# A change to a kernel

A Trainium2 kernel in raw Bass. Each change is traced through the code before it is run; then its result is given, and at the end why.

## The inputs

From the reference program:

~~~python
kernel_name = 'mk_gnn_resnorm_d1_gnn_r64_d28176'
_drawn_inputs = setup_inputs
def setup_inputs(seed: int=0):
    np.random.seed(seed)
    _w = jnp.asarray
    def _rec_inputs():
        import jax
        import jax.numpy as jnp
        _gk = jax.random.key(seed)
        x = -0.000202 + 1 * jax.random.normal(jax.random.fold_in(_gk, 1), (100000, 64), jnp.float32)
        src = jax.random.randint(jax.random.fold_in(_gk, 2), (50000,), 0, 100000, jnp.int32)
        dst = jnp.minimum((100000 * jax.random.uniform(jax.random.fold_in(_gk, 3), (50000,)) ** 2.0).astype(jnp.int32), 99999)
        _o = jnp.argsort(dst, stable=True)
        src = src[_o]
        dst = dst[_o]
        edge_attr_16 = -5.3897e-05 + 0.999841 * jax.random.normal(jax.random.fold_in(_gk, 12), (50000, 16), jnp.float32)
        return (x, src, dst, edge_attr_16)
    x, src, dst, edge_attr_16 = _rec_inputs()
    def _L0_gnn_setup():
        import jax, jax.numpy as jnp
        import numpy as np
        N_NODES = 100000
        N_EDGES = 25000
        D_IN = 64
        D_OUT = 64
        D_EDGE = 16
        NEG_SLOPE = 0.01
        LN_EPS = 1e-05
        key = jax.random.key(seed)
        ks = jax.random.split(key, 8)
        x = jax.random.normal(ks[0], (N_NODES, D_IN), dtype=jnp.float32)
        edge_attr = jax.random.normal(ks[1], (N_EDGES, D_EDGE), dtype=jnp.float32)
        W1 = jax.random.normal(ks[2], (D_OUT, D_IN + D_EDGE), dtype=jnp.float32) * 0.1
        W2 = jax.random.normal(ks[3], (D_OUT, D_IN), dtype=jnp.float32) * 0.1
        att_l = jax.random.normal(ks[4], (D_OUT,), dtype=jnp.float32) * 0.1
        att_r = jax.random.normal(ks[5], (D_IN,), dtype=jnp.float32) * 0.1
        bias = jnp.zeros((D_OUT,), dtype=jnp.float32)
        ln_gamma = jnp.ones((D_OUT,), dtype=jnp.float32)
        ln_beta = jnp.zeros((D_OUT,), dtype=jnp.float32)
        src = jax.random.randint(ks[6], (N_EDGES,), 0, N_NODES)
        dst = jax.random.randint(ks[7], (N_EDGES,), 0, N_NODES)
        return {'x': x, 'edge_attr': edge_attr, 'W1': W1, 'W2': W2, 'att_l': att_l, 'att_r': att_r, 'bias': bias, 'ln_gamma': ln_gamma, 'ln_beta': ln_beta, 'src': src, 'dst': dst}
    _L0_gnn_all = _L0_gnn_setup()
    _L0_gnn_in = {k: v for k, v in _L0_gnn_all.items() if k in ('W1', 'W2', 'att_l', 'att_r', 'bias', 'ln_gamma', 'ln_beta')}
    del _L0_gnn_all
    return {'x': x, 'src': src, 'dst': dst, 'edge_attr_16': edge_attr_16, 'L0_gnn_W1': _L0_gnn_in['W1'], 'L0_gnn_W2': _L0_gnn_in['W2'], 'L0_gnn_att_l': _L0_gnn_in['att_l'], 'L0_gnn_att_r': _L0_gnn_in['att_r'], 'L0_gnn_bias': _L0_gnn_in['bias'], 'L0_gnn_ln_gamma': _L0_gnn_in['ln_gamma'], 'L0_gnn_ln_beta': _L0_gnn_in['ln_beta']}
def setup_inputs(seed=0):
    import zlib
    import numpy as np
    out = dict(_drawn_inputs(seed))
    spreads = {'L0_gnn_bias': (0.0, 0.1), 'L0_gnn_ln_gamma': (1.0, 0.2), 'L0_gnn_ln_beta': (0.0, 0.1)}
    factors = {}
    for name, (base, spread) in spreads.items():
        noise = np.random.default_rng([zlib.crc32(name.encode()), seed]).standard_normal(out[name].shape)
        drawn = base * np.exp(spread * noise) if base else spread * noise
        out[name] = jnp.asarray(drawn.astype(out[name].dtype))
    for name, factor in factors.items():
        out[name] = (out[name] * factor).astype(out[name].dtype)
    return out
~~~

## The kernel

This version passes the check below.

~~~python
import concourse.bass as bass
from concourse import mybir
from contextlib import ExitStack
def gnn_resnorm(nc, x, src, dst, edge_attr, W1, W2, att_l, att_r, bias, gamma, beta, out):
    f32, i32 = mybir.dt.float32, mybir.dt.int32
    ALU, ACT, AX = mybir.AluOpType, mybir.ActivationFunctionType, mybir.AxisListType.X
    P = 128
    NODES, D = x.shape
    EDGES, DE = edge_attr.shape
    GC = 14
    GROUPS = 28
    COLS = GC * GROUPS
    FULLP = EDGES // COLS
    REST = EDGES - FULLP * COLS
    assert FULLP == P - 1 and 0 < REST <= COLS
    J = 28
    BLOCKS = GROUPS
    LASTN = NODES - (BLOCKS - 1) * P * J
    LJ = 32
    LP = LASTN // LJ
    assert LP * LJ == LASTN and LP <= P
    JM = max(J, LJ)
    H = GC // 2
    E1 = D + 1
    EPS, SLOPE = 1e-5, 0.01
    BIG = 1e30
    FAR = 1 << 20
    CH = 2000
    CHUNKS = EDGES // CH
    assert CHUNKS * CH == EDGES
    WORDS = 2 + DE
    ranked = nc.dram_tensor("ranked_edges", (EDGES, WORDS), i32).ap()
    spill = nc.dram_tensor("xdst_rows", (P, COLS * D), f32).ap()
    run_sums = nc.dram_tensor("run_sums", (P * GROUPS, (D + 1) * GC), f32).ap()
    def dense(t, b, last):
        if last:
            return t[(BLOCKS - 1) * P * J:NODES, :].rearrange("(p j) f -> p j f", p=LP)
        return t[bass.ds(b * (P * J), P * J), :].rearrange("(p j) f -> p j f", p=P)
    def group(t, g, n=GC):
        return t[:, bass.ds(g * n, n)]
    ctx = ExitStack()
    with ctx:
        def sb(name, shape, dt=f32):
            return ctx.enter_context(nc.sbuf_tensor(name, shape, dt))
        def sem(name):
            return ctx.enter_context(nc.semaphore(name))
        def pair(name):
            return [sem(f"{name}{b}") for b in range(2)]
        ident = sb("ident", [P, P])
        ones = sb("ones", [P, P])
        eps = sb("eps", [P, 1])
        reach = sb("reach", [P, P])
        far = sb("far", [P, P])
        w1 = sb("w1", [D, D + DE])
        w2 = sb("w2", [D, 2 * D])
        w1d = sb("w1d", [D, 2 * D])
        centre = sb("centre", [D, D])
        al = sb("al", [D, 1])
        alrep = sb("alrep", [D, P])
        rows = sb("rows", [P, 4, D])
        arow, brow, grow, erow = (rows[:, k, :] for k in range(4))
        vrow = sb("vrow", [P, D + DE])
        wc = sb("wc", [P, E1])
        brep = sb("brep", [P, H, E1])
        crow = sb("crow", [P, D])
        sc = sb("sc", [P, 8])
        srci = sb("srci", [P, COLS], i32)
        dsti = sb("dsti", [P, COLS], i32)
        dstg = sb("dstg", [P, COLS], i32)
        nxti = sb("nxti", [P, 1], i32)
        dstf = sb("dstf", [P, COLS])
        nxtf = sb("nxtf", [P, 1])
        ea = sb("ea", [P, COLS])
        fmax = sb("fmax", [P, COLS + 1])
        s1 = sb("s1", [P, COLS])
        pen = sb("pen", [P, COLS + 1])
        same = sb("same", [P, COLS + 1])
        isfirst = sb("isfirst", [P, COLS])
        firstrow = sb("firstrow", [P, 4], i32)
        scat = sb("scat", [P, COLS], i32)
        xt = sb("xt", [P, GROUPS, E1, GC])
        idx = [sb(f"idx{b}", [P, 2, GC], i32) for b in range(2)]
        xs = [sb(f"xs{b}", [P, GC, D]) for b in range(2)]
        xd = [sb(f"xd{b}", [P, GC, D]) for b in range(2)]
        xsT = [sb(f"xsT{b}", [P, H, P]) for b in range(2)]
        xin = [sb(f"xin{b}", [P, JM, D]) for b in range(2)]
        yb = [sb(f"yb{b}", [P, JM, D]) for b in range(2)]
        flag = sb("flag", [P, 2])
        flagi = sb("flagi", [P, 1], i32)
        numbers = sb("numbers", [P, 4, GC], i32)
        rec = sb("rec", [P, GC, WORDS], i32)
        reci = sb("reci", [P, GC], i32)
        work = sb("work", [P, GC, D])
        sq = sb("sq", [P, JM, D])
        sq2 = sb("sq2", [P, 2 * GC, D])
        st = sb("st", [P, 4, JM])
        st2 = [sb(f"st2{b}", [P, 4, GC]) for b in range(2)]
        score = sb("score", [P, GC])
        shift = sb("shift", [P, GC])
        down = [sb(f"down{b}", [P, 2, GC]) for b in range(2)]
        decay = sb("decay", [P, E1, GC])
        prev = sb("prev", [P, E1])
        ends = sb("ends", [P, 2, P])
        brought = sb("brought", [P, 1])
        pull = ends[:, 0, :]
        carry = sb("carry", [P, E1])
        own = sb("own", [P, E1])
        pick = sb("pick", [P, GC])
        few = sb("few", [P, 8])
        zero = sb("zero", [P, 1])
        psT = [ctx.enter_context(nc.psum_tensor(f"psT{b}", [P, 2, 512], f32)) for b in range(2)]
        psX = [ctx.enter_context(nc.psum_tensor(f"psX{b}", [P, 2, 512], f32)) for b in range(2)]
        s_const = sem("s_const")
        s_ones = sem("s_ones")
        s_pads = sem("s_pads")
        s_load = sem("s_load")
        s_bad = sem("s_bad")
        s_badp = sem("s_badp")
        s_flag = sem("s_flag")
        s_iota = sem("s_iota")
        s_row = sem("s_row")
        s_rowu = sem("s_rowu")
        s_rank = sem("s_rank")
        s_rec = sem("s_rec")
        s_rsc = sem("s_rsc")
        s_again = sem("s_again")
        s_edge = sem("s_edge")
        s_attr = sem("s_attr")
        s_alrep = sem("s_alrep")
        s_wps = sem("s_wps")
        s_wsb = sem("s_wsb")
        s_idx = pair("s_idx")
        s_gs = pair("s_gs")
        s_gd = pair("s_gd")
        s_tr = pair("s_tr")
        s_tc = pair("s_tc")
        s_xm = pair("s_xm")
        s_xc = pair("s_xc")
        s_er = pair("s_er")
        s_sp = pair("s_sp")
        s_xin = pair("s_xin")
        s_xu = pair("s_xu")
        s_yc = pair("s_yc")
        s_sq = pair("s_sq")
        s_y = pair("s_y")
        s_st = pair("s_st")
        s_var = pair("s_var")
        s_dev = pair("s_dev")
        s_bv = sem("s_bv")
        s_bd = sem("s_bd")
        s_v = sem("s_v")
        s_dn = pair("s_dn")
        s_w = pair("s_w")
        s_dc = pair("s_dc")
        s_ends = sem("s_ends")
        s_endp = sem("s_endp")
        s_farr = sem("s_farr")
        s_dia = sem("s_dia")
        s_spr = sem("s_spr")
        s_pl = sem("s_pl")
        s_ple = sem("s_ple")
        s_rch = sem("s_rch")
        s_cps = sem("s_cps")
        s_fc = sem("s_fc")
        s_fe = sem("s_fe")
        s_re = pair("s_re")
        s_all = sem("s_all")
        s_asq = pair("s_asq")
        s_b = pair("s_b")
        s_bsq = pair("s_bsq")
        s_av = pair("s_av")
        s_dump = sem("s_dump")
        s_fxd = sem("s_fxd")
        s_fown = sem("s_fown")
        s_fvar = sem("s_fvar")
        s_fdev = sem("s_fdev")
        s_fz = sem("s_fz")
        s_fsc = sem("s_fsc")
        s_ad = pair("s_ad")
        s_bvar = pair("s_bvar")
        s_bdev = pair("s_bdev")
        s_bi = pair("s_bi")
        s_z = [sem(f"s_z{q}") for q in range(4)]
        s_sc = [sem(f"s_sc{q}") for q in range(4)]
        attr = xt[:, :, :, :].rearrange("p g f c -> p (g f c)")[:, 0:COLS * DE].rearrange("p (c f) -> p c f", f=DE)
        STEPS_OF_ROUND = 32
        rooms = xt[:, :, :, :].rearrange("p g f c -> p (g f c)")[:, COLS * DE:COLS * DE + 5 * CH].rearrange(
            "p (k n) -> p k n", n=CH)
        rowi, place_i = rooms[:, 0, :].bitcast(i32), rooms[:, 3, :].bitcast(i32)
        rowf, place, less, tie = (rooms[:, k, :] for k in range(1, 5))
        def unsorted(eng):
            eng.wait_ge(s_flag, 1)
            return eng.If(eng.value_load(flagi[0:1, 0:1]) > 0)
        block = ctx.enter_context(nc.Block())
        class Steps:
            base, n = 0, 0
            def __call__(self, ins):
                ins.then_inc(s_v, 1)
                self.n += 1
                nc.vector.wait_ge(s_v, self.base + self.n)
        found = xin[0][:, :, :].rearrange("p j f -> p (j f)")[:, 0:E1 * GC]
        def rows_of(q):
            return yb[q % 2][:, (q // 2) * GC:(q // 2 + 1) * GC, :]
        def numbers_of(q):
            return numbers[:, q, :]
        def square_a(b):
            return sq[:, b * GC:(b + 1) * GC, :]
        def square_b(b):
            return sq2[:, b * GC:(b + 1) * GC, :]
        def back_of(q, r):
            if q < 2 and isinstance(r, int) and r == 0:
                return xs[0] if q else sq2[:, GC:2 * GC, :]
            return xd[q % 2]
        def in_turn(eng, work_, after, before=None, step=None):
            def round_of_four(r, todo=range(4), last=False):
                for q in todo:
                    if before and not (last and q == 3):
                        before((q + 1) % 4, r + (q + 1) // 4)
                    work_(q, r)
                    if q != todo[0] or q == 0:
                        after((q - 1) % 4, r + (q - 1) // 4)
            rounds = GROUPS // 4
            if before:
                before(2, 0)
            round_of_four(0, range(2, 4))
            if step:
                start, step.n = step.n, 0
            with eng.Fori(1, rounds - 1) as r:
                if step:
                    step.base = (r - 1) * STEPS_OF_ROUND + start
                round_of_four(r)
            if step:
                assert step.n == STEPS_OF_ROUND, step.n
                step.base, step.n = 0, start + (rounds - 2) * STEPS_OF_ROUND
            round_of_four(rounds - 1, last=True)
            after(3, rounds - 1)
        def wait_free(eng, s, count):
            if not (isinstance(count, int) and count == 0):
                eng.wait_ge(s, count)
        def sums_of(g):
            return xt[:, bass.ds(g, 1), :, :].rearrange("p g f c -> p c (g f)")
        def over(row, n, width=D):
            return row.unsqueeze(1).broadcast_to([row.shape[0], n, width])
        def along(cols, width=D):
            return cols.unsqueeze(2).broadcast_to([cols.shape[0], cols.shape[1], width])
        @block.sync
        def _(sp):
            def edges(to, a, s):
                with nc.allow_non_contiguous_dma(reason="sorted edges are loaded word by word"):
                    sp.dma_start(to[0:FULLP], a[0:FULLP * COLS].rearrange("(p c) ... -> p c ...", p=FULLP)
                                 ).then_inc(s, 16)
                    sp.dma_start(to[FULLP:P, 0:REST], a[FULLP * COLS:EDGES].rearrange("(p c) ... -> p c ...", p=1)
                                 ).then_inc(s, 16)
            def neighbours(a, s):
                with nc.allow_non_contiguous_dma(reason="one number for each partition"):
                    sp.dma_start(nxti[0:FULLP, :], a[COLS:EDGES:COLS, :]).then_inc(s, 16)
            sp.wait_ge(s_pads, 1)
            edges(dsti[:, :], dst, s_edge)
            neighbours(dst.unsqueeze(1), s_edge)
            edges(srci[:, :], src, s_edge)
            for b in range(2):
                sp.dma_start(xin[b][:, 0:J, :], dense(x, b, False)).then_inc(s_xin[b], 16)
            sp.dma_start(w1[:, :], W1).then_inc(s_load, 16)
            for k in range(2):
                sp.dma_start(w2[:, k * D:(k + 1) * D], W2).then_inc(s_load, 16)
                sp.dma_start(w1d[:, k * D:(k + 1) * D], W1[:, 0:D]).then_inc(s_load, 16)
            with nc.allow_non_contiguous_dma(reason="one number for each partition"):
                sp.dma_start(al[:, :], att_l.unsqueeze(1)).then_inc(s_load, 16)
            for k, row in enumerate((att_r, bias, gamma, beta)):
                sp.dma_start(rows[:, k, :], row.unsqueeze(0).broadcast_to([P, D])).then_inc(s_load, 16)
            sp.wait_ge(s_pads, 2)
            edges(attr, edge_attr, s_attr)
            with unsorted(sp):
                def chunk(k):
                    sp.dma_start(rowi, dst[bass.ds(k * CH, CH)].unsqueeze(0).broadcast_to([P, CH])).then_inc(s_row, 16)
                chunk(0)
                with sp.Fori(1, CHUNKS) as k:
                    sp.wait_ge(s_rowu, k)
                    chunk(k)
                sp.wait_ge(s_rsc, 16 * COLS)
                edges(dsti[:, :], ranked[:, 1], s_again)
                neighbours(ranked[:, 1:2], s_again)
                edges(srci[:, :], ranked[:, 0], s_again)
                edges(attr.bitcast(i32), ranked[:, 2:WORDS], s_again)
            def stores(i):
                for b in range(2):
                    g = i * 2 + b
                    sp.wait_ge(s_xu[b], i + 1)
                    sp.dma_start(xin[b][:, 0:J, :], dense(x, g + 2, False)).then_inc(s_xin[b], 16)
                    sp.wait_ge(s_y[b], i + 1)
                    sp.dma_start(dense(out, g, False), yb[b][:, 0:J, :]).then_inc(s_st[b], 16)
                    sp.wait_ge(s_er[b], i + 1)
                    sp.dma_start(group(spill, g, GC * D), xd[b][:, :, :].rearrange("p c f -> p (c f)")
                                 ).then_inc(s_sp[b], 16)
            pairs = GROUPS // 2
            with sp.Fori(0, pairs - 2) as i:
                stores(i)
            i = pairs - 2
            for b in range(2):
                sp.wait_ge(s_xu[b], i + 1)
                np_, nj = (LP, LJ) if b else (P, J)
                sp.dma_start(xin[b][0:np_, 0:nj, :], dense(x, 2 * i + b + 2, b == 1)).then_inc(s_xin[b], 16)
                sp.wait_ge(s_y[b], i + 1)
                sp.dma_start(dense(out, 2 * i + b, False), yb[b][:, 0:J, :]).then_inc(s_st[b], 16)
                sp.wait_ge(s_er[b], i + 1)
                sp.dma_start(group(spill, 2 * i + b, GC * D), xd[b][:, :, :].rearrange("p c f -> p (c f)")
                             ).then_inc(s_sp[b], 16)
            i = pairs - 1
            for b in range(2):
                np_, nj = (LP, LJ) if b else (P, J)
                sp.wait_ge(s_y[b], i + 1)
                sp.dma_start(dense(out, 2 * i + b, b == 1), yb[b][0:np_, 0:nj, :]).then_inc(s_st[b], 16)
            def back(q, r, n):
                sp.dma_start(back_of(q, r)[:, :, :].rearrange("p c f -> p (c f)"), group(spill, n, GC * D)
                             ).then_inc(s_re[q % 2], 16)
            def last_spill(b):
                sp.wait_ge(s_er[b], pairs)
                sp.dma_start(group(spill, 2 * i + b, GC * D), xd[b][:, :, :].rearrange("p c f -> p (c f)")
                             ).then_inc(s_sp[b], 16)
            def dump(n):
                flat = xt[:, :, :, :].rearrange("p g f c -> p (g f c)")
                sp.dma_start(run_sums[:, :].rearrange("(p g) w -> p (g w)", p=P)[:, bass.ds(n * (E1 * GC), 2 * E1 * GC)],
                             flat[:, bass.ds(n * (E1 * GC), 2 * E1 * GC)]).then_inc(s_dump, 16)
            sp.wait_ge(s_sp[0], 16)
            back(0, 0, 0)
            last_spill(0)
            sp.wait_ge(s_tr[0], pairs)
            sp.wait_ge(s_sp[1], 16)
            back(1, 0, 1)
            last_spill(1)
            for b in range(2):
                sp.wait_ge(s_sp[b], 16 * pairs)
                back(2 + b, 0, 2 + b)
            sp.wait_ge(s_all, 1)
            dump(0)
            dump(2)
            with sp.Fori(1, pairs - 1) as i:
                for b in range(2):
                    sp.wait_ge(s_b[b], i + 1)
                    back(b, i, i * 2 + b + 2)
                dump(i * 2 + 2)
            sp.wait_ge(s_dump, 16 * pairs)
            for b in range(2):
                sp.wait_ge(s_st[b], 16 * pairs)
        @block.gpsimd
        def _(pool):
            nc.gpsimd.memset(dsti[:, :], FAR)
            nc.gpsimd.memset(nxti[:, :], 2 * FAR)
            nc.gpsimd.memset(srci[:, :], 0).then_inc(s_pads, 1)
            nc.gpsimd.memset(ones[:, :], 1.0).then_inc(s_ones, 1)
            nc.gpsimd.memset(attr, 0.0).then_inc(s_pads, 1)
            nc.gpsimd.memset(ident[:, :], 0.0)
            nc.gpsimd.memset(eps[:, :], EPS)
            nc.gpsimd.memset(zero[:, :], 0.0)
            nc.gpsimd.iota(firstrow[:, 0:1], pattern=[[0, 1]], base=0, channel_multiplier=GROUPS)
            nc.gpsimd.memset(centre[:, :], -1.0 / D).then_inc(s_const, 1)
            pool.wait_ge(s_const, 1)
            nc.gpsimd.affine_select(out=ident[:, :], in_=ident[:, :], compare_op=ALU.not_equal, fill=1.0,
                                    base=0, pattern=[[1, P]], channel_multiplier=-1)
            nc.gpsimd.affine_select(out=reach[:, :], in_=ones[:, :], compare_op=ALU.is_gt, fill=0.0,
                                    base=0, pattern=[[1, P]], channel_multiplier=-1)
            nc.gpsimd.affine_select(out=far[:, :], in_=ones[:, :], compare_op=ALU.is_gt, fill=0.0,
                                    base=0, pattern=[[-1, P]], channel_multiplier=1)
            nc.gpsimd.affine_select(out=centre[:, :], in_=centre[:, :], compare_op=ALU.not_equal, fill=1.0 - 1.0 / D,
                                    base=0, pattern=[[1, D]], channel_multiplier=-1).then_inc(s_const, 1)
            with unsorted(pool):
                nc.gpsimd.iota(ea[:, :].bitcast(i32), pattern=[[1, COLS]], base=0, channel_multiplier=COLS)
                nc.gpsimd.iota(place_i, pattern=[[1, CH]], base=0, channel_multiplier=0).then_inc(s_iota, 1)
                pool.wait_ge(s_attr, 32)
                pool.wait_ge(s_rank, 1)
                with pool.Fori(0, GROUPS) as g:
                    now, out_ = pool.to_reg(g + 1), pool.to_reg(g * (16 * GC) + 16 * GC)
                    nc.gpsimd.tensor_copy(rec[:, :, 0], group(srci, g))
                    nc.gpsimd.tensor_copy(rec[:, :, 1], group(dsti, g))
                    nc.gpsimd.tensor_copy(rec[:, :, 2:WORDS], attr[:, bass.ds(g * GC, GC), :].bitcast(i32))
                    nc.gpsimd.tensor_copy(reci[:, :], group(scat, g)).then_inc(s_rec, 1)
                    pool.wait_ge(s_const, 1)
                    pool.wait_ge(s_rec, now)
                    for k in range(GC):
                        nc.gpsimd.indirect_dma_start(ranked[:, :], bass.IndirectOffsetOnAxis(
                            ap=reci[:, k:k + 1], axis=0), rec[:, k, :], None,
                            bounds_check=EDGES - 1, oob_is_err=False).then_inc(s_rsc, 16)
                    pool.wait_ge(s_const, 1)
                    pool.wait_ge(s_rsc, out_)
            def gathers(i):
                first = isinstance(i, int)
                before, after, spilled = (i, i + 1, i * 16) if first else (
                    i, pool.to_reg(i + 1), pool.to_reg(i * 16))
                for b in range(2):
                    pool.wait_ge(s_const, 1)
                    pool.wait_ge(s_idx[b], after)
                    wait_free(pool, s_tr[b], before)
                    for k in range(GC):
                        nc.gpsimd.indirect_dma_start(xs[b][:, k, :], None, x[:, :], bass.IndirectOffsetOnAxis(
                            ap=idx[b][:, 0, k:k + 1], axis=0)).then_inc(s_gs[b], 16)
                    pool.wait_ge(s_const, 1)
                    wait_free(pool, s_sp[b], spilled)
                    for k in range(GC):
                        nc.gpsimd.indirect_dma_start(xd[b][:, k, :], None, x[:, :], bass.IndirectOffsetOnAxis(
                            ap=idx[b][:, 1, k:k + 1], axis=0)).then_inc(s_gd[b], 16)
            gathers(0)
            with pool.Fori(1, GROUPS // 2) as i:
                gathers(i)
            for b in range(2):
                pool.wait_ge(s_st[b], 16 * (GROUPS // 2))
            nc.gpsimd.indirect_dma_start(xin[1][:, 0, :], None, x[:, :], bass.IndirectOffsetOnAxis(
                ap=dstg[:, 0:1], axis=0)).then_inc(s_fxd, 16)
            def scatters(r):
                after = r + 1 if isinstance(r, int) else pool.to_reg(r + 1)
                for q in range(4):
                    pool.wait_ge(s_const, 1)
                    pool.wait_ge(s_z[q], after)
                    for k in range(GC):
                        nc.gpsimd.indirect_dma_start(out[:, :], bass.IndirectOffsetOnAxis(
                            ap=numbers_of(q)[:, k:k + 1], axis=0), rows_of(q)[:, k, :], None,
                            bounds_check=NODES - 1, oob_is_err=False).then_inc(s_sc[q], 16)
            with pool.Fori(0, GROUPS // 4 - 1) as r:
                scatters(r)
            pool.wait_ge(s_dump, 16 * (GROUPS // 2))
            nc.gpsimd.indirect_dma_start(found, None, run_sums[:, :], bass.IndirectOffsetOnAxis(
                ap=firstrow[:, 1:2], axis=0)).then_inc(s_fown, 16)
            scatters(GROUPS // 4 - 1)
            pool.wait_ge(s_fz, 1)
            nc.gpsimd.indirect_dma_start(out[:, :], bass.IndirectOffsetOnAxis(ap=firstrow[:, 2:3], axis=0),
                                         xin[1][:, 0, :], None, bounds_check=NODES - 1, oob_is_err=False
                                         ).then_inc(s_fsc, 16)
            for q in range(4):
                pool.wait_ge(s_sc[q], 16 * GC * (GROUPS // 4))
            pool.wait_ge(s_fsc, 16)
        @block.scalar
        def _(act):
            def deviation(total, bias=eps):
                return nc.scalar.activation(total, total, ACT.Sqrt, scale=1.0 / D, bias=bias[0:total.shape[0], :])
            act.wait_ge(s_const, 1)
            act.wait_ge(s_bv, 1)
            deviation(sc[:, 1:2]).then_inc(s_bd, 1)
            def copies(b, i):
                act.wait_ge(s_tr[b], i + 1)
                wait_free(act, s_xm[b], i)
                nc.scalar.copy(xsT[b][:, 0:4, :].rearrange("p k e -> p (k e)"), psT[b][:, 0, :])
                nc.scalar.copy(xsT[b][:, 4:H, :].rearrange("p k e -> p (k e)"), psT[b][:, 1, 0:(H - 4) * P]
                               ).then_inc(s_tc[b], 1)
            def dense_part(b, i, np_=P, nj=J):
                act.wait_ge(s_yc[b], i + 1)
                nc.scalar.activation(sq[0:np_, 0:nj, :], yb[b][0:np_, 0:nj, :], ACT.Square).then_inc(s_sq[b], 1)
                act.wait_ge(s_var[b], i + 1)
                deviation(st[0:np_, 1, 0:nj]).then_inc(s_dev[b], 1)
            def weights(b, i):
                act.wait_ge(s_dn[b], i + 1)
                nc.scalar.activation(down[b][:, :, :], down[b][:, :, :], ACT.Exp).then_inc(s_w[b], 1)
                act.wait_ge(s_w[b], i + 1)
                nc.scalar.copy(decay[:, :, 1:GC], over(down[b][:, 0, 1:GC], E1, GC - 1)).then_inc(s_dc[b], 1)
            def part(i):
                for b in range(2):
                    copies(b, i)
                    dense_part(b, i)
                    weights(b, i)
            def squares_of_sums(q, r):
                b, g = q % 2, r * 4 + q
                nc.scalar.activation(square_a(b), sums_of(g)[:, :, 0:D], ACT.Square).then_inc(s_asq[b], 1)
            def middle(q, r):
                b, i = q % 2, r * 2 + q // 2
                act.wait_ge(s_av[b], i + 1)
                deviation(st2[b][:, 1, :], zero).then_inc(s_ad[b], 1)
                act.wait_ge(s_b[b], i + 1)
                nc.scalar.activation(square_b(b), rows_of(q), ACT.Square).then_inc(s_bsq[b], 1)
            def scaled(q, r):
                b, i = q % 2, r * 2 + q // 2
                act.wait_ge(s_bvar[b], i + 1)
                deviation(st2[b][:, 3, :]).then_inc(s_bdev[b], 1)
                act.wait_ge(s_bi[b], i + 1)
                for k in range(GC):
                    last_row = nc.scalar.mul(rows_of(q)[:, k, :], rows_of(q)[:, k, :], st2[b][:, 3, k:k + 1])
                last_row.then_inc(s_z[q], 1)
            part(0)
            with act.Fori(1, GROUPS // 2 - 1) as i:
                part(i)
            end = GROUPS // 2 - 1
            dense_part(0, end)
            dense_part(1, end, LP, LJ)
            squares_of_sums(0, 0)
            squares_of_sums(1, 0)
            copies(0, end)
            weights(0, end)
            middle(0, 0)
            scaled(0, 0)
            copies(1, end)
            middle(1, 0)
            scaled(1, 0)
            weights(1, end)
            act.wait_ge(s_all, 1)
            in_turn(act, middle, scaled, before=squares_of_sums)
            act.wait_ge(s_pl, 1)
            nc.scalar.activation(pull, pull, ACT.Exp).then_inc(s_ple, 1)
            act.wait_ge(s_fc, 1)
            nc.scalar.activation(few[:, 0:2], few[:, 0:2], ACT.Exp).then_inc(s_fe, 1)
            for k, bias_ in enumerate((zero, eps)):
                act.wait_ge(s_fvar, k + 1)
                deviation(few[:, 3:4], bias_).then_inc(s_fdev, 1)
        @block.tensor
        def _(pe):
            pe.wait_ge(s_ones, 1)
            pe.wait_ge(s_bad, 1)
            nc.tensor.matmul(psT[1][:, 1, 0:1], ones[:, :], flag[:, 0:1], start=True, stop=True).then_inc(s_badp, 1)
            pe.wait_ge(s_load, 16 * 10)
            pe.wait_ge(s_alrep, 1)
            nc.tensor.matmul(psT[0][:, 0, 0:D + DE], alrep[:, :], w1[:, :], start=True, stop=True)
            nc.tensor.matmul(psT[0][:, 1, 0:D], w2[:, :], centre[:, :], start=True, stop=True)
            nc.tensor.matmul(psT[1][:, 0, 0:1], w1d[:, :], al[:, :], start=True, stop=True).then_inc(s_wps, 1)
            pe.wait_ge(s_wsb, 1)
            pe.wait_ge(s_ends, 1)
            nc.tensor.matmul(psX[0][:, 0, 0:2 * P], ones[:, :], ends[:, :, :].rearrange("p k q -> p (k q)"),
                             start=True, stop=True).then_inc(s_endp, 1)
            pe.wait_ge(s_farr, 1)
            def products(i):
                for b in range(2):
                    pe.wait_ge(s_gs[b], i * (16 * GC) + 16 * GC)
                    wait_free(pe, s_tc[b], i)
                    for k in range(H):
                        last = nc.tensor.transpose(psT[b][:, k // 4, (k % 4) * P:(k % 4 + 1) * P],
                                                   xs[b][:, 2 * k:2 * k + 2, :].rearrange("p c f -> p (c f)"),
                                                   ident[:, :])
                    last.then_inc(s_tr[b], 1)
                    pe.wait_ge(s_tc[b], i + 1)
                    wait_free(pe, s_xc[b], i)
                    for h in range(2):
                        half = slice(D * h, D * (h + 1))
                        nc.tensor.matmul(psX[b][:, h, 0:H * E1], ones[half, :],
                                         brep[half, :, :].rearrange("p c f -> p (c f)"), start=True, stop=False)
                        for k in range(H):
                            last = nc.tensor.matmul(psX[b][:, h, k * E1:(k + 1) * E1], xsT[b][half, k, :],
                                                    wc[half, :], start=False, stop=(k == H - 1))
                    last.then_inc(s_xm[b], 1)
            products(0)
            with pe.Fori(1, GROUPS // 2) as i:
                products(i)
            for b in range(2):
                pe.wait_ge(s_tc[b], GROUPS // 2)
            for k in range(2):
                pe.wait_ge(s_dia, k + 1)
                nc.tensor.matmul(psT[k][:, 0, 0:P], ones[:, :], ends[:, k, :], start=True, stop=True).then_inc(s_spr, 1)
            pe.wait_ge(s_xc[0], GROUPS // 2)
            pe.wait_ge(s_rch, 1)
            nc.tensor.matmul(psX[0][:, 0, 0:E1], pull, prev[:, :], start=True, stop=True).then_inc(s_cps, 1)
        @block.vector
        def _(dve):
            V = nc.vector
            step = Steps()
            def done(ins, s, count):
                ins.then_inc(s, 1)
                dve.wait_ge(s, count)
            def copy_idx(g, b):
                V.tensor_copy(idx[b][:, 0, :], group(srci, g))
                V.tensor_copy(idx[b][:, 1, :], group(dstg, g)).then_inc(s_idx[b], 1)
            dfirst, dlast = dstf[:, 0:1], dstf[:, COLS - 1:COLS]
            dve.wait_ge(s_edge, 16 * 5)
            V.tensor_copy(nxtf[:, :], nxti[:, :])
            step(V.tensor_copy(dstf[:, :], dsti[:, :]))
            V.tensor_tensor(same[:, 0:COLS - 1], dstf[:, 1:COLS], dstf[:, 0:COLS - 1], ALU.is_lt)
            step(V.tensor_tensor(same[:, COLS - 1:COLS], nxtf[:, :], dlast, ALU.is_lt))
            V.tensor_reduce(flag[:, 0:1], same[:, 0:COLS], AX, ALU.add).then_inc(s_bad, 1)
            dve.wait_ge(s_badp, 1)
            V.tensor_copy(flagi[:, :], psT[1][:, 1, 0:1]).then_inc(s_flag, 1)
            with unsorted(dve):
                def then(ins):
                    dve.drain()
                rank = fmax[:, 0:COLS]
                dve.wait_ge(s_iota, 1)
                V.tensor_copy(place, place_i)
                then(V.tensor_copy(s1[:, :], ea[:, :].bitcast(i32)))
                then(V.memset(rank, 0.0))
                with dve.Fori(0, CHUNKS) as k:
                    dve.wait_ge(s_row, k * 16 + 16)
                    V.tensor_copy(rowf, rowi).then_inc(s_rowu, 1)
                    dve.drain()
                    with dve.Fori(0, COLS) as c:
                        mine = dstf[:, bass.ds(c, 1)]
                        V.tensor_scalar(less, rowf, mine, None, ALU.is_lt)
                        then(V.tensor_scalar(tie, place, s1[:, bass.ds(c, 1)], None, ALU.is_lt))
                        then(V.scalar_tensor_tensor(tie, rowf, mine, tie, ALU.is_equal, ALU.mult))
                        then(V.tensor_tensor(less, less, tie, ALU.add))
                        then(V.tensor_reduce(flag[:, 1:2], less, AX, ALU.add))
                        then(V.tensor_tensor(rank[:, bass.ds(c, 1)], rank[:, bass.ds(c, 1)], flag[:, 1:2], ALU.add))
                    then(V.tensor_scalar(s1[:, :], s1[:, :], float(CH), None, ALU.subtract))
                V.tensor_copy(scat[:, :], rank).then_inc(s_rank, 1)
                dve.wait_ge(s_again, 16 * 7)
                V.tensor_copy(nxtf[:, :], nxti[:, :])
                then(V.tensor_copy(dstf[:, :], dsti[:, :]))
            step(V.scalar_tensor_tensor(dstg[:, :], dstf[:, :], float(FAR), dstf[:, :], ALU.is_lt, ALU.mult))
            for b in range(2):
                copy_idx(b, b)
            dve.wait_ge(s_load, 16 * 10)
            dve.wait_ge(s_const, 2)
            V.tensor_copy(alrep[:, :], al[:, 0:1].broadcast_to([D, P])).then_inc(s_alrep, 1)
            step(V.tensor_reduce(sc[:, 0:1], brow, AX, ALU.add))
            step(V.tensor_scalar(sc[:, 0:1], sc[:, 0:1], 1.0 / D, None, ALU.mult))
            step(V.tensor_scalar(brow, brow, sc[:, 0:1], None, ALU.subtract))
            step(V.tensor_tensor(crow[:, :], brow, brow, ALU.mult))
            V.tensor_reduce(sc[:, 1:2], crow[:, :], AX, ALU.add).then_inc(s_bv, 1)
            dve.wait_ge(s_bd, 1)
            step(V.reciprocal(sc[:, 2:3], sc[:, 1:2]))
            step(V.tensor_scalar(crow[:, :], brow, sc[:, 2:3], None, ALU.mult))
            step(V.tensor_tensor(crow[:, :], crow[:, :], grow, ALU.mult))
            step(V.tensor_tensor(crow[:, :], crow[:, :], erow, ALU.add))
            step(V.memset(brep[:, :, :], 0.0))
            step(V.tensor_scalar(brep[:, :, 0:D], over(brow, H), 1.0 / D, None, ALU.mult))
            dve.wait_ge(s_wps, 1)
            step(V.tensor_copy(vrow[:, :], psT[0][:, 0, 0:D + DE]))
            step(V.tensor_copy(wc[:, 0:D], psT[0][:, 1, 0:D]))
            done(V.tensor_copy(wc[:, D:E1], psT[1][:, 0, 0:1]), s_wsb, 1)
            dve.wait_ge(s_attr, 32)
            step(V.tensor_tensor(attr, attr, over(vrow[:, D:D + DE], COLS, DE), ALU.mult))
            step(V.tensor_reduce(ea[:, :], attr, AX, ALU.add))
            step(V.memset(same[:, 0:1], 0.0))
            V.tensor_tensor(same[:, 1:COLS], dstf[:, 1:COLS], dstf[:, 0:COLS - 1], ALU.is_equal)
            step(V.tensor_tensor(same[:, COLS:COLS + 1], dlast, nxtf[:, :], ALU.is_equal))
            V.tensor_scalar(pen[:, :], same[:, :], 1.0, BIG, ALU.subtract, ALU.mult)
            V.tensor_scalar(isfirst[:, :], dstf[:, :], dfirst, None, ALU.is_equal)
            V.memset(decay[:, :, 0:1], 0.0)
            V.memset(prev[:, :], 0.0)
            V.memset(fmax[:, 0:1], -BIG)
            step(V.scalar_tensor_tensor(s1[:, :], same[:, 1:COLS + 1], float(FAR), dstf[:, :], ALU.mult, ALU.add))
            V.tensor_tensor(few[:, 2:3], isfirst[:, COLS - 1:COLS], same[:, COLS:COLS + 1], ALU.mult)
            V.tensor_copy(few[:, 0:1], firstrow[:, 0:1])
            step(V.tensor_reduce(few[:, 1:2], isfirst[:, :].rearrange("p (g c) -> p g c", c=GC)[:, 1:GROUPS, 0],
                                 AX, ALU.add))
            step(V.tensor_tensor(few[:, 0:1], few[:, 0:1], few[:, 1:2], ALU.add))
            V.tensor_copy(firstrow[:, 1:2], few[:, 0:1])
            step(V.scalar_tensor_tensor(few[:, 2:3], few[:, 2:3], float(FAR), dfirst, ALU.mult, ALU.add))
            V.tensor_copy(firstrow[:, 2:3], few[:, 2:3])
            step(V.scalar_tensor_tensor(s1[:, :], isfirst[:, :], float(FAR), s1[:, :], ALU.mult, ALU.add))
            V.tensor_copy(scat[:, :], s1[:, :])
            for k, end in enumerate((dfirst, dlast)):
                ins = V.tensor_scalar(ends[:, k, :], ident[:, :], end, None, ALU.mult)
            ins.then_inc(s_ends, 1)
            dve.wait_ge(s_endp, 1)
            spread = psX[0][:, 0, 0:2 * P].rearrange("p (k q) -> p k q", q=P)
            step(V.scalar_tensor_tensor(reach[:, :], spread[:, 0, :], dlast, reach[:, :], ALU.is_equal, ALU.mult))
            step(V.scalar_tensor_tensor(far[:, :], spread[:, 1, :], dfirst, far[:, :], ALU.is_equal, ALU.mult))
            done(V.tensor_scalar(far[:, :], far[:, :], 1.0, BIG, ALU.subtract, ALU.mult), s_farr, 1)
            def dense_part(b, i, np_=P, nj=J):
                y, q, t = yb[b][0:np_, 0:nj, :], sq[0:np_, 0:nj, :], st[0:np_, :, 0:nj]
                dve.wait_ge(s_xin[b], i * 16 + 16)
                wait_free(dve, s_st[b], i * 16)
                done(V.tensor_tensor(y, xin[b][0:np_, 0:nj, :], over(crow[0:np_, :], nj), ALU.add), s_xu[b], i + 1)
                step(V.tensor_reduce(t[:, 0, :], y, AX, ALU.add))
                step(V.tensor_scalar(t[:, 0, :], t[:, 0, :], 1.0 / D, None, ALU.mult))
                done(V.tensor_tensor(y, y, along(t[:, 0, :]), ALU.subtract), s_yc[b], i + 1)
                dve.wait_ge(s_sq[b], i + 1)
                V.tensor_reduce(t[:, 1, :], q, AX, ALU.add).then_inc(s_var[b], 1)
                dve.wait_ge(s_dev[b], i + 1)
                step(V.reciprocal(t[:, 1, :], t[:, 1, :]))
                V.tensor_tensor(y, y, along(t[:, 1, :]), ALU.mult).then_inc(s_y[b], 1)
            def edge_part(b, i, last=False):
                g = i * 2 + b
                dve.wait_ge(s_gs[b], i * (16 * GC) + 16 * GC)
                dve.wait_ge(s_gd[b], i * (16 * GC) + 16 * GC)
                if not last:
                    copy_idx(g + 2, b)
                step(V.tensor_tensor(work[:, :, :], xd[b][:, :, :], over(arow, GC), ALU.mult))
                step(V.tensor_reduce(score[:, :], work[:, :, :], AX, ALU.add))
                V.tensor_tensor(xd[b][:, :, :], xd[b][:, :, :], over(erow, GC), ALU.add).then_inc(s_er[b], 1)
                step(V.tensor_tensor(score[:, :], score[:, :], group(ea, g), ALU.add))
                dve.wait_ge(s_xm[b], i + 1)
                product = psX[b][:, :, 0:H * E1].rearrange("p h (k f) -> p h k f", f=E1)
                by_bank = "p (k h) -> p h k"
                halves = score[:, :].rearrange(by_bank, h=2)
                step(V.tensor_tensor(halves, halves, product[:, :, :, D], ALU.add))
                step(V.scalar_tensor_tensor(score[:, :], score[:, :], SLOPE, score[:, :], ALU.mult, ALU.max))
                before, now = group(fmax, g), fmax[:, bass.ds(g * GC + 1, GC)]
                step(V.tensor_tensor_scan(now, group(pen, g), score[:, :], before[:, 0:1], ALU.add, ALU.max))
                V.tensor_tensor(down[b][:, 1, :], score[:, :], now, ALU.subtract)
                step(V.tensor_tensor(shift[:, :], before, group(pen, g), ALU.add))
                V.tensor_tensor(down[b][:, 0, :], shift[:, :], now, ALU.subtract).then_inc(s_dn[b], 1)
                dve.wait_ge(s_w[b], i + 1)
                rows_ = xt[:, bass.ds(g, 1), :, :].rearrange("p g f c -> p (g f) c")
                V.tensor_copy(rows_[:, D, :], down[b][:, 1, :])
                into = rows_[:, 0:D, :].rearrange("p f (k h) -> p h k f", h=2)
                weight = down[b][:, 1, :].rearrange(by_bank, h=2)
                for h in range(2):
                    ins = V.tensor_tensor(into[:, h], product[:, h, :, 0:D], along(weight[:, h, :]), ALU.mult)
                done(ins, s_xc[b], i + 1)
                step(V.scalar_tensor_tensor(rows_[:, :, 0], prev[:, :], down[b][:, 0, 0:1], rows_[:, :, 0],
                                            ALU.mult, ALU.add))
                dve.wait_ge(s_dc[b], i + 1)
                flat = rows_.rearrange("p f c -> p (f c)")
                step(V.tensor_tensor_scan(flat, decay[:, :, :].rearrange("p f c -> p (f c)"), flat, 0.0,
                                          ALU.mult, ALU.add))
                step(V.tensor_copy(prev[:, :], rows_[:, :, GC - 1]))
            def repeat(count, body):
                start = step.n
                body(0)
                assert step.n == start + PER[body.__name__], (body.__name__, step.n - start)
                with dve.Fori(1, count) as i:
                    step.base, step.n = i * PER[body.__name__] + start, 0
                    body(i)
                step.base, step.n = 0, start + count * PER[body.__name__]
            PER = {"dense_and_er": 2 * 13}
            def dense_and_er(i):
                for b in range(2):
                    dense_part(b, i)
                    edge_part(b, i)
            repeat(GROUPS // 2 - 1, dense_and_er)
            def rows_out(q, r):
                b, i, g = q % 2, r * 2 + q // 2, r * 4 + q
                y, sums = rows_of(q), sums_of(g)
                den, rs, mu, _ = (st2[b][:, k, :] for k in range(4))
                step(V.scalar_tensor_tensor(den, sums[:, :, D], EPS * D, sums[:, :, D], ALU.mult, ALU.mult))
                dve.wait_ge(s_asq[b], i + 1)
                step(V.tensor_reduce(rs, square_a(b), AX, ALU.add))
                V.tensor_tensor(rs, rs, den, ALU.add).then_inc(s_av[b], 1)
                wait_free(dve, s_sc[q], r * (16 * GC))
                V.tensor_copy(numbers_of(q), group(scat, g))
                dve.wait_ge(s_ad[b], i + 1)
                step(V.reciprocal(rs, rs))
                step(V.tensor_tensor(y, sums[:, :, 0:D], along(rs), ALU.mult))
                step(V.tensor_tensor(y, y, over(grow, GC), ALU.mult))
                dve.wait_ge(s_re[b], i * 16 + 16)
                step(V.tensor_tensor(y, y, back_of(q, r)[:, :, :], ALU.add))
                step(V.tensor_reduce(mu, y, AX, ALU.add))
                step(V.tensor_scalar(mu, mu, 1.0 / D, None, ALU.mult))
                V.tensor_tensor(y, y, along(mu), ALU.subtract).then_inc(s_b[b], 1)
            def variances(q, r):
                b, i = q % 2, r * 2 + q // 2
                dv = st2[b][:, 3, :]
                dve.wait_ge(s_bsq[b], i + 1)
                V.tensor_reduce(dv, square_b(b), AX, ALU.add).then_inc(s_bvar[b], 1)
                dve.wait_ge(s_bdev[b], i + 1)
                V.reciprocal(dv, dv).then_inc(s_bi[b], 1)
            end = GROUPS // 2 - 1
            dense_part(0, end)
            dense_part(1, end, LP, LJ)
            edge_part(0, end, True)
            for q in range(2):
                dve.wait_ge(s_st[q], 16 * (end + 1))
                rows_out(q, 0)
                variances(q, 0)
            edge_part(1, end, True)
            V.tensor_copy(few[:, 4:5], prev[:, D:E1]).then_inc(s_all, 1)
            in_turn(dve, rows_out, variances, step=step)
            for k, end in enumerate((fmax[:, COLS:COLS + 1], brought[:, :])):
                if k == 1:
                    step(V.tensor_tensor(far[:, :], psT[0][:, 0, 0:P], far[:, :], ALU.add))
                    step(V.tensor_reduce(brought[:, :], far[:, :], AX, ALU.max))
                V.tensor_scalar(ends[:, k, :], ident[:, :], end, None, ALU.mult).then_inc(s_dia, 1)
                dve.wait_ge(s_spr, k + 1)
            step(V.tensor_scalar(pull, psT[1][:, 0, 0:P], -1.0, fmax[:, COLS:COLS + 1], ALU.mult, ALU.add))
            V.tensor_scalar(pull, pull, 0.0, None, ALU.min).then_inc(s_pl, 1)
            dve.wait_ge(s_ple, 1)
            done(V.tensor_tensor(pull, pull, reach[:, :], ALU.mult), s_rch, 1)
            at, top = s1[:, :], few[:, 2:3]
            V.tensor_tensor(at[:, 0:COLS - 1], isfirst[:, 0:COLS - 1], isfirst[:, 1:COLS], ALU.subtract)
            step(V.tensor_copy(at[:, COLS - 1:COLS], isfirst[:, COLS - 1:COLS]))
            V.tensor_reduce(pick[:, :], at.rearrange("p (g c) -> p c g", c=GC), AX, ALU.add)
            step(V.tensor_tensor(ea[:, :], at, fmax[:, 1:COLS + 1], ALU.mult))
            step(V.tensor_reduce(few[:, 0:1], ea[:, :], AX, ALU.add))
            step(V.tensor_tensor(top, few[:, 0:1], brought[:, :], ALU.max))
            V.tensor_tensor(few[:, 1:2], brought[:, :], top, ALU.subtract)
            V.tensor_tensor(few[:, 0:1], few[:, 0:1], top, ALU.subtract).then_inc(s_fc, 1)
            dve.wait_ge(s_cps, 1)
            V.tensor_copy(carry[:, :], psX[0][:, 0, 0:E1])
            dve.wait_ge(s_fown, 16)
            step(V.tensor_tensor(decay[:, :, :], found.rearrange("p (f c) -> p f c", c=GC), over(pick[:, :], E1, GC),
                                 ALU.mult))
            step(V.tensor_reduce(own[:, :], decay[:, :, :], AX, ALU.add))
            dve.wait_ge(s_fe, 1)
            step(V.tensor_scalar(own[:, :], own[:, :], few[:, 0:1], None, ALU.mult))
            step(V.scalar_tensor_tensor(own[:, :], carry[:, :], few[:, 1:2], own[:, :], ALU.mult, ALU.add))
            row, total, squares, y = own[:, 0:D], few[:, 3:4], work[:, 0, :], xin[1][:, 0, :]
            V.scalar_tensor_tensor(few[:, 2:3], own[:, D:E1], EPS * D, own[:, D:E1], ALU.mult, ALU.mult)
            step(V.tensor_tensor(squares, row, row, ALU.mult))
            step(V.tensor_reduce(total, squares, AX, ALU.add))
            V.tensor_tensor(total, total, few[:, 2:3], ALU.add).then_inc(s_fvar, 1)
            dve.wait_ge(s_fdev, 1)
            step(V.reciprocal(total, total))
            step(V.tensor_scalar(row, row, total, None, ALU.mult))
            step(V.tensor_tensor(row, row, grow, ALU.mult))
            step(V.tensor_tensor(row, row, erow, ALU.add))
            dve.wait_ge(s_fxd, 16)
            step(V.tensor_tensor(y, y, row, ALU.add))
            step(V.tensor_reduce(few[:, 5:6], y, AX, ALU.add))
            step(V.tensor_scalar(few[:, 5:6], few[:, 5:6], 1.0 / D, None, ALU.mult))
            step(V.tensor_scalar(y, y, few[:, 5:6], None, ALU.subtract))
            step(V.tensor_tensor(squares, y, y, ALU.mult))
            V.tensor_reduce(total, squares, AX, ALU.add).then_inc(s_fvar, 1)
            dve.wait_ge(s_fdev, 2)
            step(V.reciprocal(total, total))
            V.tensor_scalar(y, y, total, None, ALU.mult).then_inc(s_fz, 1)
def kernel(**inputs):
    import numpy as _np
    import concourse.bacc as _bacc
    from concourse import mybir as _mybir
    from concourse.bass_utils import run_bass_kernel_spmd as _run
    nc = _bacc.Bacc("TRN2", target_bir_lowering=False, num_devices=1)
    arrays, args = {}, []
    for name in ("x", "src", "dst", "edge_attr_16", "L0_gnn_W1", "L0_gnn_W2", "L0_gnn_att_l", "L0_gnn_att_r",
                 "L0_gnn_bias", "L0_gnn_ln_gamma", "L0_gnn_ln_beta"):
        a = _np.ascontiguousarray(inputs[name])
        arrays[f"in_{name}_dram"] = a
        args.append(nc.dram_tensor(f"in_{name}_dram", a.shape, _mybir.dt.from_np(a.dtype), kind="ExternalInput").ap())
    args.append(nc.dram_tensor("out_0_dram", (100000, 64), _mybir.dt.float32, kind="ExternalOutput").ap())
    gnn_resnorm(nc, *args)
    r = _run(nc, [arrays], core_ids=[0])
    return r.results[0]["out_0_dram"]
~~~

## The check

Each version is built for the chip and then run in the instruction-level simulator with its race detector on. The run must end, and the outputs must be finite and agree with the reference within bounds. A version can fail by a data race, a semaphore race, a deadlock, NaN or inf, wrong values, a read of memory that it has not written, or a refusal by the build. The simulator fills memory that was never written with NaN and refuses most reads of bytes that still belong to an earlier tile. The race detector takes semaphore waits and drains, with what follows from them, as order. Queue order serves between TensorE's matmuls and transposes, except in the row-tile case below; on another engine it does not order a compute instruction's write after an earlier compute instruction's read, whatever the distance. It also counts as data races, when nothing orders them, two engines on one PSUM bank and 32-partition quadrant, reads included; two matmuls from different row tiles of one tiling mode into one bank and quadrant; and two Pool instructions in which different Q7 cores both read or both write the same 16 partitions, the cores being counted from each operand's start partition. A wait on an engine's compute instruction covers its earlier compute instructions. Most reads of SBUF or PSUM bytes last written under another tensor's name are refused, padding included.

## Change 1, to the kernel above

~~~diff
--- before.py
+++ after.py
@@ -198,6 +198,7 @@
                 ins.then_inc(s_v, 1)
                 self.n += 1
                 nc.vector.wait_ge(s_v, self.base + self.n)
+        first_row = xin[1][:, JM - 1, :]
         found = xin[0][:, :, :].rearrange("p j f -> p (j f)")[:, 0:E1 * GC]
         def rows_of(q):
             return yb[q % 2][:, (q // 2) * GC:(q // 2 + 1) * GC, :]
@@ -209,7 +210,7 @@
             return sq2[:, b * GC:(b + 1) * GC, :]
         def back_of(q, r):
             if q < 2 and isinstance(r, int) and r == 0:
-                return xs[0] if q else sq2[:, GC:2 * GC, :]
+                return xin[q][:, 0:GC, :]
             return xd[q % 2]
         def in_turn(eng, work_, after, before=None, step=None):
             def round_of_four(r, todo=range(4), last=False):
@@ -321,13 +322,12 @@
                 flat = xt[:, :, :, :].rearrange("p g f c -> p (g f c)")
                 sp.dma_start(run_sums[:, :].rearrange("(p g) w -> p (g w)", p=P)[:, bass.ds(n * (E1 * GC), 2 * E1 * GC)],
                              flat[:, bass.ds(n * (E1 * GC), 2 * E1 * GC)]).then_inc(s_dump, 16)
-            sp.wait_ge(s_sp[0], 16)
-            back(0, 0, 0)
-            last_spill(0)
-            sp.wait_ge(s_tr[0], pairs)
-            sp.wait_ge(s_sp[1], 16)
-            back(1, 0, 1)
-            last_spill(1)
+            for b in range(2):
+                sp.wait_ge(s_xu[b], pairs)
+                sp.wait_ge(s_sp[b], 16)
+                back(b, 0, b)
+            for b in range(2):
+                last_spill(b)
             for b in range(2):
                 sp.wait_ge(s_sp[b], 16 * pairs)
                 back(2 + b, 0, 2 + b)
@@ -403,7 +403,7 @@
                 gathers(i)
             for b in range(2):
                 pool.wait_ge(s_st[b], 16 * (GROUPS // 2))
-            nc.gpsimd.indirect_dma_start(xin[1][:, 0, :], None, x[:, :], bass.IndirectOffsetOnAxis(
+            nc.gpsimd.indirect_dma_start(first_row, None, x[:, :], bass.IndirectOffsetOnAxis(
                 ap=dstg[:, 0:1], axis=0)).then_inc(s_fxd, 16)
             def scatters(r):
                 after = r + 1 if isinstance(r, int) else pool.to_reg(r + 1)
@@ -422,7 +422,7 @@
             scatters(GROUPS // 4 - 1)
             pool.wait_ge(s_fz, 1)
             nc.gpsimd.indirect_dma_start(out[:, :], bass.IndirectOffsetOnAxis(ap=firstrow[:, 2:3], axis=0),
-                                         xin[1][:, 0, :], None, bounds_check=NODES - 1, oob_is_err=False
+                                         first_row, None, bounds_check=NODES - 1, oob_is_err=False
                                          ).then_inc(s_fsc, 16)
             for q in range(4):
                 pool.wait_ge(s_sc[q], 16 * GC * (GROUPS // 4))
@@ -480,13 +480,13 @@
             dense_part(1, end, LP, LJ)
             squares_of_sums(0, 0)
             squares_of_sums(1, 0)
-            copies(0, end)
-            weights(0, end)
             middle(0, 0)
             scaled(0, 0)
-            copies(1, end)
+            copies(0, end)
             middle(1, 0)
             scaled(1, 0)
+            weights(0, end)
+            copies(1, end)
             weights(1, end)
             act.wait_ge(s_all, 1)
             in_turn(act, middle, scaled, before=squares_of_sums)
@@ -730,12 +730,12 @@
             end = GROUPS // 2 - 1
             dense_part(0, end)
             dense_part(1, end, LP, LJ)
-            edge_part(0, end, True)
             for q in range(2):
                 dve.wait_ge(s_st[q], 16 * (end + 1))
                 rows_out(q, 0)
                 variances(q, 0)
-            edge_part(1, end, True)
+            for b in range(2):
+                edge_part(b, end, True)
             V.tensor_copy(few[:, 4:5], prev[:, D:E1]).then_inc(s_all, 1)
             in_turn(dve, rows_out, variances, step=step)
             for k, end in enumerate((fmax[:, COLS:COLS + 1], brought[:, :])):
@@ -766,7 +766,7 @@
             dve.wait_ge(s_fe, 1)
             step(V.tensor_scalar(own[:, :], own[:, :], few[:, 0:1], None, ALU.mult))
             step(V.scalar_tensor_tensor(own[:, :], carry[:, :], few[:, 1:2], own[:, :], ALU.mult, ALU.add))
-            row, total, squares, y = own[:, 0:D], few[:, 3:4], work[:, 0, :], xin[1][:, 0, :]
+            row, total, squares, y = own[:, 0:D], few[:, 3:4], work[:, 0, :], first_row
             V.scalar_tensor_tensor(few[:, 2:3], own[:, D:E1], EPS * D, own[:, D:E1], ALU.mult, ALU.mult)
             step(V.tensor_tensor(squares, row, row, ALU.mult))
             step(V.tensor_reduce(total, squares, AX, ALU.add))
~~~

### Trace

1. The hunks in diff order.
 - New name `first_row = xin[1][:, JM - 1, :]`.
 - `back_of(q, 0)` for q < 2 moves from `sq2[:, GC:2*GC]` and `xs[0]` to `xin[q][:, 0:GC, :]`.
 - SP: both early `back` DMAs come first, behind new waits `s_xu[b] >= pairs`; the wait `s_tr[0] >= pairs` goes; both `last_spill` calls follow.
 - Pool: the gather under `s_fxd` and the final scatter use `first_row`.
 - ACT: `copies(0,end)` now follows `scaled(0,0)`; `weights(0,end)` and `copies(1,end)` follow `scaled(1,0)`.
 - DVE: `edge_part(0,end)` moves behind both `rows_out/variances`, next to `edge_part(1,end)`.
 - DVE tail: `y` is `first_row`.

2. Sizes. 27 blocks of 3584 nodes give 96768, so LASTN = 3232, LJ = 32, LP = 101, JM = 32. `first_row` is row 31, in bounds, shape [128, 64] like the old slice. `back_of` covers rows 0..13, 896 floats, matching GC*D. `found` takes 910 floats of `xin[0]`, rows 0..13 and 14 floats of row 14. No allocation is added.

3. Can the early back DMA overwrite `xin[b]` while it is in use? Loads into `xin[b]` number 1 + 12 + 1 = 14. Each `dense_part` waits `s_xin[b]`, and the add that reads `xin` increments `s_xu[b]`. SP waits `s_xu[b] >= 14`, the increment of `dense_part(b, 13)`, so the final load and its only read are done. Closed for both b.

4. Does the early back read spilled bytes? `s_sp[b] >= 16` means at least spill 0. Spill i+1 follows `s_er[b]`, which follows gather i+1, which waits `s_sp[b] >= 16*(i+1)`; spills on one semaphore never overlap, so 16 belongs to spill 0. The later last spills write groups 26 and 27, while the backs read groups 0 and 1: disjoint DRAM columns.

5. Could two backs share `s_re[b]` in flight? `back(2+b)` waits `s_sp[b] >= 224`, hence `last_spill(b)`, hence `s_er[b] >= 14` from `edge_part(b,13)`. That part now follows `rows_out(b,0)`, which waited `s_re[b] >= 16`. The second increment of 16 therefore starts only after the first was seen, as the Trainium skill's DMA page on completion counts wants. No semaphore race arises here.

6. Does `xd[b]` get overwritten early by `back(2+b)`? The last spill has read it, and DVE's in-place add raised `s_er[b]`, covering the earlier multiply. In the SP loop at i = 1, `s_b[b] >= 2` stands before the next write to `xd[b]`; at i = 12 it is `s_b[b] >= 13`. Closed.

7. `found` in `xin[0]`: Pool writes it after `s_dump >= 224`. The first dump waits `s_all`, raised by DVE after `rows_out(0,0)` read `back_of(0,0)` and after its `s_re[0]` wait. Both the earlier DMA write and the read are ordered before it.

8. `first_row`: the gather waits `s_st[1] >= 224`. That chain is load, `s_xin`, DVE add, `s_y`, store, `s_st`, so the last load's row 31 on partitions 0..100 is consumed. The gather writes all 128 partitions, including 101..127 that no load ever filled at row 31. It may run beside `back(1,0,1)`, but rows 0..13 and row 31 share no bytes. DVE waits `s_fxd >= 16` before use; the final scatter waits `s_fz`.

9. Removed `s_tr[0] >= pairs` protected only `xs[0]` from the back DMA. `xs[0]` is now written by Pool gathers alone, under `s_tr[0]`. The half of `sq2` used by `square_b(1)` also loses its DMA writer; its first writer is `middle(1,0)`, read after `s_bsq[1]`.

10. Deadlock, walking the final pair. ACT finishes `dense_part(1,13)`, then squares 0 and 1 (`s_asq` = 1 each). DVE `rows_out(0,0)` sees `s_st[0] >= 224`, which SP issued after `s_y[0] >= 14`, and `s_asq[0]`; ACT `middle(0,0)` gives `s_ad[0]`; `s_re[0]` comes from SP, after its waits on `s_y[1]`, `s_xu[0]` and `s_sp[0]`. `s_b`, `s_bsq`, `s_bvar`, `s_bdev`, `s_bi` then alternate, and `s_z[0]` rises.
 ACT `copies(0,13)` waits `s_tr[0] >= 14` and `s_xm[0] >= 13`. Pool's gather 13 needs `s_idx[0] >= 14` (1 + 13 increments, the last in edge part 12) and `s_sp[0] >= 208`, both earlier. PE needs `s_tc[0] >= 13`. Thus it proceeds without `edge_part(0,13)`.
 `middle(1,0)` and `scaled(1,0)` pair with DVE's second pass; `back(1)` precedes the `s_er[0] >= 14` wait on SP, so `s_re[1]` is not trapped.
 Then `edge_part(0,13)` finds `s_xm[0] = 14`, raises `s_dn[0]`; `weights(0,13)` gives `s_w` and `s_dc`. `copies(1,13)` waits `s_tr[1] >= 14`, PE's next work after b = 0; then `edge_part(1,13)` and `weights(1,13)` complete, and `s_all` rises. No cycle.

11. Adjacent edge parts on DVE, a new neighbourhood. `edge_part(0,13)` ends with a stepped copy to `prev`, covering all its reads before b = 1 writes `work`, `score` or `shift`. ACT rewrites `decay` only after `s_dn[1] >= 14`, raised after the b = 0 scan was stepped. The wait inside `rows_out(2,0)` finds `st2[0]` long free.

12. Does moved ACT work touch a PSUM bank someone else uses? `copies(0,13)` reads `psT[0]`; PE next writes `psX[0]`, after `s_tc[0] >= 14`, and only then `psT[1]`. DVE `rows_out` uses no PSUM. `edge_part(0)` reads `psX[0]` while PE writes `psX[1]`. PE reaches its tail matmul on `psT[0]` only after `s_tc` = 14 and `s_dia`. Different banks or a wait between the two throughout.

13. `sq`: squares overwrite it after `s_var[1] >= 14`, raised by the DVE reduce reading it. `sums_of(0)` and `sums_of(1)` were written in pair 0, disjoint from groups 26 and 27 written during the moved parts.

14. Python details: `last_spill` uses `i = pairs - 1` before the later Fori rebinds `i`; DVE `end` is rebound only later. Step totals move but stay sequential, since each `step` waits on its own running count, and 32 per round is unchanged.

15. Forecast: no fault was found. The riskiest access is the early back DMA into `xin[b]`, closed by `sp.wait_ge(s_xu[b], pairs)`; next is the concurrent Pool gather into `xin[1]`, closed by row 31 lying outside `0:GC`. The version is expected to pass.

Verdict before the run: it passes the check (chance of passing: 95 in 100).

### Result

The version passed the check.

## Why change 1 passed

A near version failed with a data race:

~~~text
RaceCondition: Single-core race (core 0)
WRITE(xin1) without proper synchronization with prior op WRITE(xin1) that updates s_re1 to 16, but this WRITE only waited on s_re1 >= 0. Both are SDMA packets (numbered per (queue, engine) ring, over the whole run, in the order their producers registered them): prior is packets on HWDGE queue of SP (qSPDynamicHW) engines 0,1,2,3,4,5,6,7,8,9,10,11,12,13,14,15 (#100 on engine 0); current is packets on SWDGE queue 0 (qPoolDynamic) engines 0,1,2,3,4,5,6,7,8,9,10,11,12,13,14,15 (#784 on engine 0): different DMA queues, and nothing but a waited semaphore orders packets across queues. Remedy: wait th [cut]
[cut]
~~~

From that version to this one:

~~~diff
--- before.py
+++ after.py
@@ -199,4 +199,5 @@
                 self.n += 1
                 nc.vector.wait_ge(s_v, self.base + self.n)
+        first_row = xin[1][:, JM - 1, :]
         found = xin[0][:, :, :].rearrange("p j f -> p (j f)")[:, 0:E1 * GC]
         def rows_of(q):
@@ -403,5 +404,5 @@
             for b in range(2):
                 pool.wait_ge(s_st[b], 16 * (GROUPS // 2))
-            nc.gpsimd.indirect_dma_start(xin[1][:, 0, :], None, x[:, :], bass.IndirectOffsetOnAxis(
+            nc.gpsimd.indirect_dma_start(first_row, None, x[:, :], bass.IndirectOffsetOnAxis(
                 ap=dstg[:, 0:1], axis=0)).then_inc(s_fxd, 16)
             def scatters(r):
@@ -422,5 +423,5 @@
             pool.wait_ge(s_fz, 1)
             nc.gpsimd.indirect_dma_start(out[:, :], bass.IndirectOffsetOnAxis(ap=firstrow[:, 2:3], axis=0),
-                                         xin[1][:, 0, :], None, bounds_check=NODES - 1, oob_is_err=False
+                                         first_row, None, bounds_check=NODES - 1, oob_is_err=False
                                          ).then_inc(s_fsc, 16)
             for q in range(4):
@@ -766,5 +767,5 @@
             step(V.tensor_scalar(own[:, :], own[:, :], few[:, 0:1], None, ALU.mult))
             step(V.scalar_tensor_tensor(own[:, :], carry[:, :], few[:, 1:2], own[:, :], ALU.mult, ALU.add))
-            row, total, squares, y = own[:, 0:D], few[:, 3:4], work[:, 0, :], xin[1][:, 0, :]
+            row, total, squares, y = own[:, 0:D], few[:, 3:4], work[:, 0, :], first_row
             V.scalar_tensor_tensor(few[:, 2:3], own[:, D:E1], EPS * D, own[:, D:E1], ALU.mult, ALU.mult)
             step(V.tensor_tensor(squares, row, row, ALU.mult))
~~~

The change sends spilled group 1 back into `xin[1][:, 0:GC, :]` on the SP queue, while Pool gathers one `x` row per partition into `xin[1]`. Pool waits only for `s_st[b] >= 224`. That covers the output stores and, through `s_y` and `s_xin`, the last load, but says nothing about `s_re[1]`.

The line that keeps it right is `first_row = xin[1][:, JM - 1, :]`. JM is 32, so the gather writes row 31 and the back DMA rows 0 to 13: no common byte.

In the near version the gather wrote `xin[1][:, 0, :]`, inside that range. Its message names the pair: the prior write is the SP queue's, raising `s_re1` to 16, and the current one is on the Pool queue, having waited only on `s_re1 >= 0`. The rule is in the message and in the Trainium skill's page on DMA: only a waited semaphore orders such packets. On a chip either transfer could land last, and the gather could also spoil row 0 before `rows_out(1, 0)` adds it (not run).

In the kernel before the change row 0 was safe, because group 1 came back into `xs[0]`. Another new risk, the back DMA against the last load's reader, is closed by `sp.wait_ge(s_xu[b], pairs)`.

The trace in hindsight. The forecast was right. Step 8 decided it: the gather "may run beside `back(1,0,1)`", but row 31 lies outside rows 0 to 13. Step 3 closed another new access: 1 + 12 + 1 = 14 loads, matched by `s_xu[b] >= 14`.

Step 11 is false in "The wait inside `rows_out(2,0)` finds `st2[0]` long free". The first write there, to `den`, stands before every wait of `rows_out`. It is safe because its last reader, the add of `den` that raised `s_av[0]`, was followed by DVE's wait on `s_ad[0]`.

The pass settles, for the simulator, the reordering doubts of steps 10 and 12. No step rested on left-out lines.

To carry over. When a plain DMA is redirected into a buffer that another queue's plain DMA also writes, compare the exact rows of both and look for a semaphore wait, or a drain that covers the earlier one, between them; with nothing that orders them, only disjoint bytes keep them safe.
